# A change to a kernel

A Trainium2 kernel in raw Bass. Each change is traced through the code before it is run; then its result is given, and at the end why.

## The inputs

From the reference program:

~~~python
kernel_name = 'mk_vit_tower_cls_d1_tok_img1024_r4_7347ae'
~~~

The reference program's inputs, by name, type and shape:

~~~text
x: float32 [16, 3, 112, 112]
cls_tok: float32 [1, 1, 256]
L0_tok_W: float32 [256, 768]
L0_attn_Wq: float32 [256, 256]
L0_attn_bq: float32 [256]
L0_attn_Wk: float32 [256, 256]
L0_attn_bk: float32 [256]
L0_attn_Wv: float32 [256, 256]
L0_attn_bv: float32 [256]
L0_attn_Wo: float32 [256, 256]
L0_attn_bo: float32 [256]
L0_ffn_gate_w: float32 [16, 256]
L0_ffn_w_gate: float32 [16, 256, 128]
L0_ffn_w_up: float32 [16, 256, 128]
L0_ffn_w_down: float32 [16, 128, 256]
L0_ffn_ws_gate: float32 [256, 128]
L0_ffn_ws_up: float32 [256, 128]
L0_ffn_ws_down: float32 [128, 256]
~~~

## The kernel

This version passes the check below. Parts that the changes do not touch are left out, as marked.

~~~python
from contextlib import ExitStack
import concourse.bass as bass
from concourse import mybir
F32 = mybir.dt.float32
BF16 = mybir.dt.bfloat16
ALU = mybir.AluOpType
ACT = mybir.ActivationFunctionType
AX = mybir.AxisListType
P = 128
BATCH = 16
SEQ = 50
DIM = 256
KD = DIM // P
HEADS = 16
HD = DIM // HEADS
TILES = BATCH // 2
TT = 2 * SEQ
SECOND = 64
ROWS = SECOND + SEQ
TOKENS = BATCH * SEQ
PATCH_IN = 768
KP = PATCH_IN // P
KH = KP // 2
WARM = 12
EXPERTS = 16
NEXP = EXPERTS + 1
FF = 128
WEXP = KD * 2 * FF + DIM
PAIRS = HEADS // 2
GROUPS = P // (2 * HD)
VCOL = 2 * HD + 2
VHALF = PAIRS * (HD + 1)
HALF_TILES = TILES // 2
HALF = HALF_TILES * TT
EPS = 1e-5
LN_COUNT = DIM
SLOTS = P
EXTRA = (2 * TOKENS - EXPERTS) // SLOTS
PARTS = EXPERTS + EXTRA
STEPS = -(-TOKENS // SLOTS) - 1
WIDE = TILES * EXPERTS
COUNT_COLS = TT + P + WIDE
CHUNK_COLS = EXPERTS * STEPS + 2 * EXPERTS + 1
XBUF = 8
# ... lines 45 to 50 stand in the diff
def vit_block(nc, x_patches, w_patch, cls_rows, w_q, w_k, w_v, w_o, biases, bo_row,
              w_experts, w_route, c_rope, c_ident, c_mask, c_spread, c_kmask,
              c_iota, c_power, c_count, c_chunk, c_target, xg, yt, out):
    with ExitStack() as ctx:
        def sb(name, shape, dt=F32):
            return ctx.enter_context(nc.sbuf_tensor(name, shape, dt))
        def spare_of(tensor, first, width):
            return tensor[:, :, :].rearrange("p t d -> p (t d)")[:, first:first + width]
        def sem(name):
            return ctx.enter_context(nc.semaphore(name))
# ... lines 61 to 71 stand in the diff
        wexp = sb("wexp", [P, NEXP * WEXP])
        wroute = sb("wroute", [P, KD, EXPERTS])
        rope = sb("rope", [P, 2, SEQ])
        ident = sb("ident", [P, P])
# ... lines 76 to 80 left out
        iota = sb("iota", [TT, EXPERTS])
        power = sb("power", [TT, 1])
        h = sb("h", [TT, TILES, DIM])
        hb = sb("hb", [TT, TILES, DIM])
        stats = sb("stats", [TT, 6])
        mv = sb("mv", [TT, 2 * TILES, 2])
        ve = sb("ve", [TT, 2 * TILES])
        rstd = sb("rstd", [TT, 2 * TILES])
        hln = sb("hln", [TT, 2, DIM])
        hlnT = sb("hlnT", [P, KD, TILES, TT])
        early = sb("early", [P, KD * TOKENS + TILES * 2 * VHALF])
# ... lines 92 to 98 left out
        kf = sb("kf", [P, 2, HALF])
# ... lines 100 to 102 left out
        spare = xp[0:ROWS, :, :].rearrange("p t d -> p (t d)")
        shifted = spare[:, 0:2 * HEADS * SEQ].rearrange("p (n s) -> p n s", n=2)
        probs = spare[:, 2 * HEADS * SEQ:4 * HEADS * SEQ].rearrange("p (n s) -> p n s", n=2)
        probsT = sb("probsT", [TT, 2, PAIRS, ROWS])
        mx = sb("mx", [ROWS, HEADS])
# ... lines 108 to 114 stand in the diff
        sh_sg = spare_of(xp, 0, TOKENS)
# ... lines 116 to 123 stand in the diff
        count_f = sb("count_f", [TT, COUNT_COLS])
        count = sb("count", [TT, COUNT_COLS], BF16)
        chunk = sb("chunk", [TT, CHUNK_COLS])
        target = sb("target", [TT, 2, TILES])
        goal = sb("goal", [P, PARTS], U32)
        zero = sb("zero", [P, XROW])
# ... lines 130 to 144 stand in the diff
        one = sb("one", [TT, 2, TILES, EXPERTS])
        rtmp = sb("rtmp", [TT, TILES, EXPERTS])
        top = sb("top", [TT, 8, TILES])
# ... lines 148 to 158 left out
        v_in = [sem(f"v_in{i}") for i in range(2)]
        wexp_in = sem("wexp_in")
        tok_done = sem("tok_done")
        h_ready = sem("h_ready")
        hb_ready = sem("hb_ready")
        dve_step = sem("dve_step")
        ve_ready = sem("ve_ready")
        rstd_ready = sem("rstd_ready")
        hln_ready = sem("hln_ready")
        lnT_done = sem("lnT_done")
        hlnT_ready = sem("hlnT_ready")
        hlnQ_ready = sem("hlnQ_ready")
# ... lines 171 to 179 left out
        shift_done = sem("shift_done")
        exp_done = sem("exp_done")
        pt_done = sem("pt_done")
        ptev = sem("ptev")
# ... lines 184 to 186 left out
        attnT_ready = sem("attnT_ready")
        wo_done = sem("wo_done")
        h2_ready = sem("h2_ready")
        gate_done = sem("gate_done")
# ... lines 191 to 197 stand in the diff
        xg_filled = sem("xg_filled")
        count_ready = sem("count_ready")
        chosen_ready = sem("chosen_ready")
        rank_done = sem("rank_done")
        slot_ready = sem("slot_ready")
        part_ready = sem("part_ready")
        scattered = sem("scattered")
        sh_done = sem("sh_done")
        sh_silu = sem("sh_silu")
        sh_ready = sem("sh_ready")
# ... lines 208 to 219 left out
        y_out = [sem(f"y_out{i}") for i in range(YBUF)]
        back_in = [sem(f"back_in{t}") for t in range(TILES)]
        acc_ready = sem("acc_ready")
# ... lines 223 to 228 stand in the diff
        def _(sp):
            sp.dma_start(xp[:, 0, 0:KH * TT], x_patches[:, 0, 0:KH * TT]).then_inc(x0_in[0], 16)
            sp.dma_start(wp[:, KH:KP, :], w_patch[:, KH:KP, :]).then_inc(wp_in[1], 16)
            for t in range(1, TILES):
                sp.dma_start(xp[:, t, :], x_patches[:, t, :]).then_inc(x_in[t], 16)
            sp.dma_start(wq[:, :, :], w_q).then_inc(wqk_in, 16)
            sp.dma_start(wk[:, :, :], w_k).then_inc(wqk_in, 16)
            sp.dma_start(bias[:, :], biases).then_inc(small_in, 16)
            sp.dma_start(bo[:, :], bo_row.partition_broadcast(TT)).then_inc(small_in, 16)
# ... lines 238 to 249 left out
            sp.wait_ge(ones_ready, 1)
            for half in range(2):
                sp.wait_ge(v_ready, (half + 1) * HALF_TILES)
                for b in range(2):
                    for i in range(2):
                        sp.dma_start(vbd[i * SEQ:(i + 1) * SEQ, half * TILES + b:(half + 1) * TILES:2, i, :, :],
                                     v_rows[b * SEQ:(b + 1) * SEQ, half * HALF_TILES:(half + 1) * HALF_TILES, i, :, :]
                                     ).then_inc(v_in[half], 16)
            sp.dma_start(wexp[:, :], w_experts).then_inc(wexp_in, 16)
# ... lines 259 to 264 stand in the diff
                    sp.wait_ge(goal_ready, n - XBUF + 1)
                sp.dma_start(xrows[:, n % XBUF, :], xg[n * SLOTS:(n + 1) * SLOTS, :]).then_inc(x_rows_in[n % XBUF], 16)
            sp.wait_ge(scattered, 16 * 2 * TILES)
            for n in range(PARTS):
                load_rows(n)
            for b in range(YBUF):
                sp.wait_ge(y_out[b], 16 * len(range(b, PARTS, YBUF)))
            for t in range(TILES):
                sp.dma_start(back[:, t, :, :], yt[2 * t * TT:2 * (t + 1) * TT, :].rearrange("(p i) d -> p i d", i=2)
# ... lines 274 to 279 left out
        def _(pool):
# ... lines 281 to 284 left out
            def inverse_deviation(n):
                pool.wait_ge(ve_ready, n + 1)
                nc.gpsimd.tensor_tensor(rstd[:, n:n + 1], ve[:, n:n + 1], power[:, :], ALU.pow).then_inc(rstd_ready, 1)
            def times_cosine(j):
                pool.wait_ge(qb_ready, j + 1)
                cos = rope[:, 0:1, :].to_broadcast([P, HALF // SEQ, SEQ])
                nc.gpsimd.tensor_tensor(qc[:, j % 2, :].rearrange("p (b s) -> p b s", s=SEQ),
                                        qb[:, j % 2, :].rearrange("p (b s) -> p b s", s=SEQ),
                                        cos, ALU.mult).then_inc(qc_ready, 1)
            for n in range(TILES - 1):
                inverse_deviation(n)
# ... lines 296 to 298 left out
            inverse_deviation(TILES - 1)
            for j in range(2, 8):
                times_cosine(j)
# ... lines 302 to 325 stand in the diff
                nc.gpsimd.indirect_dma_start(
                    out=yt[:, :], out_offset=bass.IndirectOffsetOnAxis(ap=goal[:, n:n + 1], axis=0),
                    in_=yrows[:, n % YBUF, :], in_offset=None,
                    bounds_check=2 * TOKENS - 1, oob_is_err=False).then_inc(y_out[n % YBUF], 16)
        @block.scalar
        def _(act):
            act.dma_start(wp[:, 0:KH, :], w_patch[:, 0:KH, :]).then_inc(wp_in[0], 16)
            act.dma_start(xp[:, 0, KH * TT:KP * TT], x_patches[:, 0, KH * TT:KP * TT]).then_inc(x0_in[1], 16)
            act.dma_start(ident[:, :], c_ident).then_inc(ident_in, 16)
# ... lines 335 to 340 left out
            def biased(j):
# ... lines 342 to 344 left out
                nc.scalar.activation(qb[:, j % 2, :], score_ps[:, j % 2, 0:HALF], ACT.Identity,
                                     bias=bias[:, (j % 4):(j % 4) + 1]).then_inc(qb_ready, 1)
            def mask_keys(j):
                half, c = j // 4, (j % 4) // 2
# ... lines 349 to 391 left out
            def turned_probs(t):
                if t >= 2:
                    act.wait_ge(o_done, t - 1)
                for c in range(KD):
                    act.wait_ge(pt_done, 2 * t + c + 1)
                    nc.scalar.copy(probsT[:, t % 2, c * GROUPS:(c + 1) * GROUPS, :],
                                   bank[c][0:TT, 0:GROUPS * ROWS].rearrange("p (n q) -> p n q", n=GROUPS)).then_inc(ptev, 1)
            def turned_outs(t):
                act.wait_ge(ot_done, t + 1)
                for c in range(KD):
# ... lines 402 to 427 stand in the diff
                if n >= 3:
                    act.wait_ge(gu_done, n - 2)
                nc.scalar.copy(xT[:, n % 3, :, :],
                               bank[2 + n % 2][:, 0:KD * SLOTS].rearrange("p (c s) -> p c s", c=KD)).then_inc(xT_ready, 1)
            def gate_silu(n):
# ... lines 433 to 435 left out
                nc.scalar.activation(sg[:, n % 2, :], bank[n % 2][:, 0:FF], ACT.Silu).then_inc(silu_ready, 1)
# ... lines 437 to 448 left out
        def _(dve):
            steps = [0]
            def in_order(instruction):
                steps[0] += 1
                instruction.then_inc(dve_step, 1)
                dve.wait_ge(dve_step, steps[0])
            def statistics(n, rows):
                in_order(nc.vector.bn_stats(stats[:, :], rows))
                in_order(nc.vector.bn_aggr(mv[:, n, :], stats[:, :]))
# ... lines 458 to 467 stand in the diff
            dve.wait_ge(cls_in, 32)
            def embedded(t):
                dve.wait_ge(tok_done, t + 1)
                nc.vector.tensor_tensor(h[:, t, :], bank[t % 2][0:TT, 0:DIM], cls[:, :], ALU.add).then_inc(h_ready, 1)
                dve.wait_ge(h_ready, t + 1)
                statistics(t, h[:, t, :])
            def rotate(j):
                half, c, keys = j // 4, (j % 4) // 2, j % 2
# ... lines 476 to 506 left out
            def shift(t):
                dve.wait_ge(s_done, t + 1)
                in_order(nc.vector.tensor_reduce(mx[:, :].rearrange("p (g s) -> p g s", g=GROUPS), tile_scores(),
                                                 AX.X, ALU.max))
                if t >= 2:
                    dve.wait_ge(exp_done, t - 1)
                nc.vector.tensor_tensor(
                    shifted[:, t % 2, :].rearrange("p (g s k) -> p g s k", g=GROUPS, k=SEQ), tile_scores(),
                    mx[:, :].rearrange("p (g s o) -> p g s o", g=GROUPS, o=1).to_broadcast([ROWS, GROUPS, 4, SEQ]),
                    ALU.subtract).then_inc(shift_done, 1)
            def normalised_outs(t):
                dve.wait_ge(o_done, t + 1)
                outs = bank[2][0:ROWS, 0:PAIRS * VCOL].rearrange("p (n i v) -> p n i v", n=PAIRS, i=2)
                in_order(nc.vector.reciprocal(rinv[:, :].rearrange("p (n i) -> p n i", i=2), outs[:, :, :, HD]))
                if t >= 2:
                    dve.wait_ge(ot_done, t - 1)
                nc.vector.tensor_tensor(
                    attn[:, t % 2, :].rearrange("p (n i d) -> p n i d", i=2, d=HD),
# ... lines 525 to 596 stand in the diff
            for i in range(2):
                in_order(nc.vector.tensor_tensor(top[:, 6 + i, :], top[:, i, :], top[:, 5, :], ALU.mult))
                in_order(nc.vector.tensor_scalar_mul(top[:, 6 + i, :], top[:, 6 + i, :], 2.5))
            for t in range(TILES):
                dve.wait_ge(sh_y_done, t + 1)
                nc.vector.tensor_tensor(h[:, t, :], h[:, t, :], score_ps[0:TT, 3 * (t % 2), 0:DIM],
                                        ALU.add).then_inc(sh_acc, 1)
# ... lines 604 to 614 left out
            for s in range(-2, PARTS):
# ... lines 616 to 619 left out
                if s >= 0:
# ... lines 621 to 623 left out
                    nc.vector.tensor_copy(yrows[:, s % YBUF, :], score_ps[:, s % 2, 0:DIM]).then_inc(y_ready, 1)
            dve.wait_ge(sh_acc, TILES)
            for t in range(TILES):
                dve.wait_ge(back_in[t], 16)
                for i in range(2):
                    nc.vector.scalar_tensor_tensor(h[:, t, :], back[:, t, i, :], top[:, 6 + i, t:t + 1], h[:, t, :],
                                                   ALU.mult, ALU.add).then_inc(acc_ready, 1)
# ... lines 631 to 646 stand in the diff
            for i in range(WARM):
                nc.tensor.matmul(bank[3][:, :], warm[:, 0:P], warm[:, :], start=True, stop=True)
            def patches(t):
# ... lines 650 to 653 left out
                for k in range(KP):
# ... lines 655 to 657 left out
                    last = nc.tensor.matmul(bank[t % 2][0:TT, 0:DIM], xp[:, t, k * TT:(k + 1) * TT], wp[:, k, :],
                                            start=(k == 0), stop=(k == KP - 1))
                last.then_inc(tok_done, 1)
            def project(j):
                half, c, w = j // 4, (j % 4) // 2, (wq, wk)[j % 2]
# ... lines 663 to 665 left out
                for k in range(KD):
                    last = nc.tensor.matmul(score_ps[:, j % 2, 0:HALF], w[:, k, c * P:(c + 1) * P],
# ... lines 668 to 706 left out
            def scores(t):
# ... lines 708 to 715 left out
                for c in range(KD):
                    for b in range(2):
                        for g in range(GROUPS):
                            rows = slice(2 * HD * g, 2 * HD * (g + 1))
                            last = nc.tensor.matmul(
                                score_ps[b * SECOND:b * SECOND + SEQ, g, c * 2 * SEQ:(c + 1) * 2 * SEQ],
                                qT[rows, c, t, b * SEQ:(b + 1) * SEQ], kM[rows, c, :, t, b * SEQ:(b + 1) * SEQ],
                                start=False, stop=True, skip_group_check=True)
                last.then_inc(s_done, 1)
            scores(0)
            def probs_turn(t):
                pe.wait_ge(exp_done, t + 1)
# ... lines 728 to 733 stand in the diff
                                                   probs[:, t % 2, col:col + 2 * SEQ], ident[0:ROWS, 0:ROWS])
                    last.then_inc(pt_done, 1)
            def weighted_values(t):
                pe.wait_ge(ptev, 2 * t + 2)
                if t % HALF_TILES == 0:
                    pe.wait_ge(v_in[t // HALF_TILES], 64)
                if t >= 1:
                    pe.wait_ge(o_ready, t)
                for n in range(PAIRS):
                    for b in range(2):
                        width = SECOND if b == 0 else SEQ
                        last = nc.tensor.matmul(bank[2][b * SECOND:b * SECOND + width, n * VCOL:(n + 1) * VCOL],
                                                probsT[:, t % 2, n, b * SECOND:b * SECOND + width],
                                                vbd[:, 2 * t + b, :, n, :], start=True, stop=True)
                last.then_inc(o_done, 1)
            def outs_turn(t):
# ... lines 750 to 816 stand in the diff
                    pe.wait_ge(sh_acc, t - 1)
                col = shared + KD * 2 * FF
                nc.tensor.matmul(score_ps[0:TT, 3 * (t % 2), 0:DIM], sh_act[:, t * TT:(t + 1) * TT],
                                 wexp[:, col:col + DIM], start=True, stop=True).then_inc(sh_y_done, 1)
            pe.wait_ge(part_ready, 1)
            first_col = [pe.value_load(part[j:j + 1, 0:1], min_val=0, max_val=EXPERTS * WEXP) for j in range(EXTRA)]
            def rows_turn(n):
# ... lines 824 to 826 left out
                for c in range(KD):
                    last = nc.tensor.transpose(bank[2 + n % 2][:, c * SLOTS:(c + 1) * SLOTS],
                                               xrows[:, n % XBUF, c * P:(c + 1) * P], ident[:, :])
                last.then_inc(xT_done, 1)
            def gate_up(n):
# ... lines 832 to 834 left out
                if n < EXPERTS:
                    for o in range(2):
                        for k in range(KD):
                            col = n * WEXP + k * 2 * FF + o * FF
# ... lines 839 to 879 left out
    rows = np.zeros((BATCH, SEQ, PATCH_IN), np.float32)
# ... lines 881 to 890 left out
    gate = np.concatenate([f("L0_ffn_w_gate"), f("L0_ffn_ws_gate")[None]]).reshape(NEXP, KD, P, FF)
# ... lines 892 to 938 left out
    xg = nc.dram_tensor("xg", (PARTS * SLOTS, XROW), F32).ap()
# ... lines 940 to 943 left out
~~~

## The check

Each version is built for the chip and then run in the instruction-level simulator with its race detector on. The run must end, and the outputs must be finite and agree with the reference within bounds. A version can fail by a data race, a semaphore race, a deadlock, NaN or inf, wrong values, a read of memory that it has not written, or a refusal by the build. The simulator fills memory that was never written with NaN and refuses most reads of bytes that still belong to an earlier tile. The race detector takes semaphore waits and drains, with what follows from them, as order. Queue order serves between TensorE's matmuls and transposes, except in the row-tile case below; on another engine it does not order a compute instruction's write after an earlier compute instruction's read, whatever the distance. It also counts as data races, when nothing orders them, two engines on one PSUM bank and 32-partition quadrant, reads included; two matmuls from different row tiles of one tiling mode into one bank and quadrant; and two Pool instructions in which different Q7 cores both read or both write the same 16 partitions, the cores being counted from each operand's start partition. A wait on an engine's compute instruction covers its earlier compute instructions. Most reads of SBUF or PSUM bytes last written under another tensor's name are refused, padding included.

## Change 1, to the kernel above

~~~diff
--- before.py
+++ after.py
@@ -45,6 +45,8 @@
 YBUF = 4
 XROW = DIM + 1
 NOWHERE = 4.0 * TOKENS
+GROUP = ((0, 4), (4, TILES))
+BY_ACT = TILES - 2
 I32 = mybir.dt.int32
 U32 = mybir.dt.uint32
 SWAP = [(i // HD) * HD + (i + HD // 2) % HD for i in range(32)]
@@ -61,11 +63,10 @@
         bank = [ctx.enter_context(nc.psum_tensor(f"bank{i}", [P, 512], F32)) for i in range(4)]
         score_ps = ctx.enter_context(nc.psum_tensor("score_ps", [P, GROUPS, 512], F32))
         xp = sb("xp", [P, TILES, KP * TT])
-        wp = sb("wp", [P, KP, DIM])
+        weights = sb("weights", [P, KP + 3 * KD, DIM])
+        wp = weights[:, 0:KP, :]
+        wq, wk, wv = (weights[:, KP + n * KD:KP + (n + 1) * KD, :] for n in range(3))
         cls = sb("cls", [TT, DIM])
-        wq = sb("wq", [P, KD, DIM])
-        wk = sb("wk", [P, KD, DIM])
-        wv = sb("wv", [P, KD, DIM])
         wo = sb("wo", [P, KD, DIM])
         bias = sb("bias", [P, 6])
         bo = sb("bo", [TT, DIM])
@@ -108,7 +109,8 @@
         rinv = sb("rinv", [ROWS, HEADS])
         attn = sb("attn", [ROWS, 2, DIM])
         attnT = sb("attnT", [P, KD, TILES, TT])
-        hlnA = spare_of(xp, 2 * TOKENS, TILES * XROW)[0:TT, :].rearrange("p (t d) -> p t d", d=XROW)
+        hlnA = early[0:TT, 0:TILES * XROW].rearrange("p (t d) -> p t d", d=XROW)
+        hlnB = weights[:, :, :].rearrange("p k d -> p (k d)")[0:TT, 0:TILES * XROW].rearrange("p (t d) -> p t d", d=XROW)
         sg = qb[:, 0, 0:2 * FF].rearrange("p (n f) -> p n f", n=2)
         act_rows = qc[:, 0, 0:2 * FF].rearrange("p (n f) -> p n f", n=2)
         actT = qs[:, 0, 0:3 * SLOTS].rearrange("p (n s) -> p n s", n=3)
@@ -116,8 +118,7 @@
         sh_act = spare_of(xp, TOKENS, TOKENS)
         xrows = kM[:, :, :, :, :].rearrange("p c i t s -> p (c i t s)")[:, 0:XBUF * XROW].rearrange(
             "p (n d) -> p n d", d=XROW)
-        xT = early[:, 0:3 * KD * SLOTS].rearrange("p (n c s) -> p n c s", n=3, c=KD)
-        hlnB = early[0:TT, 3 * KD * SLOTS:3 * KD * SLOTS + TILES * XROW].rearrange("p (t d) -> p t d", d=XROW)
+        xT = spare_of(xp, 2 * TOKENS, 3 * KD * SLOTS).rearrange("p (n c s) -> p n c s", n=3, c=KD)
         yrows = qT[:, :, :, :].rearrange("p c t s -> p (c t s)")[:, 0:YBUF * DIM].rearrange("p (n d) -> p n d", d=DIM)
         back = vbd[:, :, :, :, :].rearrange("p b i n v -> p (b i n v)")[:, 0:2 * TILES * DIM].rearrange(
             "p (t i d) -> p t i d", i=2, t=TILES)
@@ -130,15 +131,18 @@
         warm = sb("warm", [P, 512], BF16)
         chosen = sb("chosen", [TT, TILES, EXPERTS], BF16)
         more = sb("more", [TT, EXPERTS, STEPS])
-        extra = sb("extra", [TT, EXPERTS])
-        through = sb("through", [TT, EXPERTS])
-        move = sb("move", [TT, EXPERTS])
+        extra = sb("extra", [TT, 3, EXPERTS])
+        through = sb("through", [TT, 3, EXPERTS])
+        move = sb("move", [TT, 2, EXPERTS])
+        limit = sb("limit", [TT, EXPERTS])
+        late = sb("late", [TT, TILES, EXPERTS])
+        shiftm = sb("shiftm", [TT, TILES])
         moved = sb("moved", [TT, TILES, EXPERTS])
         picks = sb("picks", [TT, 2, TILES, EXPERTS])
         slot_f = sb("slot_f", [TT, 2 * TILES])
         slot = sb("slot", [TT, 2 * TILES], U32)
-        passed = sb("passed", [EXTRA, EXPERTS])
-        part_f = sb("part_f", [EXTRA, 1])
+        passed = sb("passed", [EXTRA, 2, EXPERTS])
+        part_f = sb("part_f", [EXTRA, 3])
         part = sb("part", [EXTRA, 1], I32)
         ge = sb("ge", [TT, TILES, EXPERTS])
         gs = sb("gs", [TT, TILES, EXPERTS])
@@ -191,7 +195,10 @@
         gexp_ready = sem("gexp_ready")
         count_in = sem("count_in")
         target_in = sem("target_in")
-        second_ready = sem("second_ready")
+        second_in = sem("second_in")
+        row_act = sem("row_act")
+        row_dve = sem("row_dve")
+        offset_ready = sem("offset_ready")
         tagged = sem("tagged")
         goal_ready = sem("goal_ready")
         zero_ready = sem("zero_ready")
@@ -223,6 +230,13 @@
         out_done = sem("out_done")
         block = ctx.enter_context(nc.Block())
         lnT_ps = [bank[2], bank[3]]
+        def wait_rows(engine, t):
+            if t < BY_ACT:
+                engine.wait_ge(row_act, t + 1)
+            else:
+                engine.wait_ge(row_dve, t - BY_ACT + 1)
+        def shared_ps(half, o):
+            return (score_ps[:, 0, :], score_ps[:, 3, :], bank[0], bank[1])[2 * half + o]
         def tile_scores():
             return score_ps[0:ROWS, :, 0:4 * SEQ].rearrange("p g (s k) -> p g s k", k=SEQ)
         @block.sync
@@ -259,6 +273,9 @@
             sp.wait_ge(zero_ready, 2)
             sp.dma_start(xg.rearrange("(p n) d -> p n d", p=P),
                          zero[:, :].rearrange("p (o d) -> p o d", o=1).to_broadcast([P, PARTS, XROW])).then_inc(xg_filled, 16)
+            for t in range(TILES):
+                wait_rows(sp, t)
+                sp.dma_start(hlnB[:, t, 0:DIM], hlnA[:, t, 0:DIM]).then_inc(second_in, 16)
             def load_rows(n):
                 if n >= XBUF:
                     sp.wait_ge(xT_done, n - XBUF + 1)
@@ -302,24 +319,30 @@
             pool.wait_ge(h_ready, TILES)
             for t in range(TILES):
                 nc.gpsimd.tensor_tensor(hb[:, t, :], h[:, t, :], bo[:, :], ALU.add).then_inc(hb_ready, 1)
-            for n in range(TILES, 2 * TILES):
-                pool.wait_ge(ve_ready, n + 1)
-                nc.gpsimd.tensor_tensor(rstd[:, n:n + 1], ve[:, n:n + 1], power[:, :], ALU.pow).then_inc(rstd_ready, 1)
+            for t in range(TILES):
+                inverse_deviation(TILES + t)
+                if t < BY_ACT:
+                    pool.wait_ge(rstd_ready, TILES + t + 1)
+                    nc.gpsimd.scalar_tensor_tensor(
+                        shiftm[:, t:t + 1], mv[:, TILES + t, 0:1], -1.0, rstd[:, TILES + t:TILES + t + 1],
+                        ALU.mult, ALU.mult).then_inc(offset_ready, 1)
             pool.wait_ge(target_in, 16)
-            pool.wait_ge(attnT_ready, KD * TILES)
+            for half in range(2):
+                pool.wait_ge(v_in[half], 64)
             nc.gpsimd.tensor_copy(hlnA[:, :, DIM], target[:, 0, :]).then_inc(tagged, 1)
             nc.gpsimd.tensor_copy(hlnB[:, :, DIM], target[:, 1, :]).then_inc(tagged, 1)
             pool.wait_ge(tagged, 2)
-            pool.wait_ge(hln_ready, 2 * TILES)
-            pool.wait_ge(second_ready, TILES)
             pool.wait_ge(xg_filled, 16)
-            pool.wait_ge(slot_ready, 1)
-            for t in range(TILES):
-                for i in range(2):
-                    k = i * TILES + t
-                    nc.gpsimd.indirect_dma_start(
-                        out=xg[:, :], out_offset=bass.IndirectOffsetOnAxis(ap=slot[:, k:k + 1], axis=0),
-                        in_=(hlnA, hlnB)[i][:, t, :], in_offset=None).then_inc(scattered, 16)
+            for g, (first_tile, end_tile) in enumerate(GROUP):
+                pool.wait_ge(slot_ready, g + 1)
+                for t in range(first_tile, end_tile):
+                    wait_rows(pool, t)
+                    pool.wait_ge(second_in, 16 * (t + 1))
+                    for i in range(2):
+                        k = i * TILES + t
+                        nc.gpsimd.indirect_dma_start(
+                            out=xg[:, :], out_offset=bass.IndirectOffsetOnAxis(ap=slot[:, k:k + 1], axis=0),
+                            in_=(hlnA, hlnB)[i][:, t, :], in_offset=None).then_inc(scattered, 16)
             for n in range(PARTS):
                 pool.wait_ge(goal_ready, n + 1)
                 pool.wait_ge(y_ready, n + 1)
@@ -402,26 +425,34 @@
                     src = bank[3][:, c * P:(c + 1) * P].rearrange("p (b s) -> p b s", b=2)[:, :, 0:SEQ]
                     nc.scalar.activation(attnT[:, c, t, :].rearrange("p (b s) -> p b s", b=2), src, ACT.Identity,
                                          bias=bias[:, 4 + c:5 + c]).then_inc(attnT_ready, 1)
+            def normal_rows(t):
+                act.wait_ge(offset_ready, t + 1)
+                nc.scalar.activation(hlnA[:, t, 0:DIM], h[:, t, :], ACT.Identity, bias=shiftm[:, t:t + 1],
+                                     scale=rstd[:, TILES + t:TILES + t + 1]).then_inc(row_act, 1)
+            def turned_normals(t):
+                act.wait_ge(lnT_done, TILES + t + 1)
+                nc.scalar.copy(hlnT[:, :, t, :],
+                               bank[1][:, 0:KD * TT].rearrange("p (c s) -> p c s", c=KD)).then_inc(hlnT_ready, 1)
+            def gate_exponentials(t):
+                act.wait_ge(gate_done, t + 1)
+                nc.scalar.activation(ge[:, t, :], bank[3][0:TT, 0:EXPERTS], ACT.Exp, scale=-1.0).then_inc(gexp_ready, 1)
             exponentials(0)
-            for t in range(TILES + 2):
+            for t in range(TILES + 4):
+                if 3 <= t < BY_ACT + 3:
+                    normal_rows(t - 3)
                 if t < TILES:
                     turned_probs(t)
+                if 2 <= t < TILES + 2:
+                    turned_outs(t - 2)
                 if t + 1 < TILES:
                     exponentials(t + 1)
-                if t >= 2:
-                    turned_outs(t - 2)
-            for t in range(TILES):
-                act.wait_ge(lnT_done, TILES + t + 1)
-                nc.scalar.copy(hlnT[:, :, t, :],
-                               lnT_ps[t % 2][:, 0:KD * TT].rearrange("p (c s) -> p c s", c=KD)).then_inc(hlnT_ready, 1)
-                act.wait_ge(hln_ready, TILES + t + 1)
-                nc.scalar.copy(hlnB[:, t, 0:DIM], hlnA[:, t, 0:DIM]).then_inc(second_ready, 1)
-            act.wait_ge(gate_done, TILES)
-            nc.scalar.activation(ge[:, :, :].rearrange("p t e -> p (t e)"), score_ps[0:TT, 0, 0:TILES * EXPERTS],
-                                 ACT.Exp, scale=-1.0).then_inc(gexp_ready, 1)
+                if 4 <= t:
+                    gate_exponentials(t - 4)
+                if 3 <= t < TILES + 3:
+                    turned_normals(t - 3)
             for half in range(2):
                 act.wait_ge(sh_done, half + 1)
-                nc.scalar.activation(sh_sg[:, half * HALF:(half + 1) * HALF], bank[2 * half][:, 0:HALF],
+                nc.scalar.activation(sh_sg[:, half * HALF:(half + 1) * HALF], shared_ps(half, 0)[:, 0:HALF],
                                      ACT.Silu).then_inc(sh_silu, 1)
             def rows_over(n):
                 act.wait_ge(xT_done, n + 1)
@@ -458,10 +489,9 @@
                 nc.vector.tensor_scalar_add(ve[:, n:n + 1], mv[:, n, 1:2], EPS).then_inc(ve_ready, 1)
             def normalise(n, t):
                 dve.wait_ge(rstd_ready, n + 1)
-                if 2 <= n < TILES:
+                if n >= 2:
                     dve.wait_ge(lnT_done, n - 1)
-                rows = hln[:, t % 2, :] if n < TILES else hlnA[:, t, 0:DIM]
-                nc.vector.tensor_scalar(rows, h[:, t, :], mv[:, n, 0:1], rstd[:, n:n + 1],
+                nc.vector.tensor_scalar(hln[:, t % 2, :], h[:, t, :], mv[:, n, 0:1], rstd[:, n:n + 1],
                                         ALU.subtract, ALU.mult).then_inc(hln_ready, 1)
             nc.vector.memset(warm[:, :], 0.0).then_inc(warm_ready, 1)
             nc.vector.memset(vbd[:, :, :, :, :], 0.0).then_inc(vbd_cleared, 1)
@@ -525,72 +555,116 @@
                     outs[:, :, :, 0:HD],
                     rinv[:, :].rearrange("p (n i o) -> p n i o", i=2, o=1).to_broadcast([ROWS, PAIRS, 2, HD]),
                     ALU.mult).then_inc(o_ready, 1)
-            shift(0)
-            for t in range(TILES + 1):
-                if t + 1 < TILES:
-                    shift(t + 1)
-                if t >= 1:
-                    normalised_outs(t - 1)
-            dve.wait_ge(hb_ready, TILES)
-            for t in range(TILES + 1):
-                if t < TILES:
-                    dve.wait_ge(wo_done, t + 1)
-                    nc.vector.tensor_tensor(h[:, t, :], bank[t % 2][0:TT, 0:DIM], hb[:, t, :], ALU.add).then_inc(h2_ready, 1)
-                    dve.wait_ge(h2_ready, t + 1)
-                    statistics(TILES + t, h[:, t, :])
-                if t >= 1:
-                    normalise(TILES + t - 1, t - 1)
-            dve.wait_ge(gexp_ready, 1)
-            in_order(nc.vector.tensor_scalar_add(ge[:, :, :], ge[:, :, :], 1.0))
-            in_order(nc.vector.reciprocal(gs[:, :, :], ge[:, :, :]))
-            wide = [TT, TILES, EXPERTS]
-            def column(i):
-                return top[:, i, :].rearrange("p (t o) -> p t o", o=1).to_broadcast(wide)
-            iotas = iota[:, :].rearrange("p (o e) -> p o e", o=1).to_broadcast(wide)
-            def choose(i):
-                in_order(nc.vector.tensor_reduce(top[:, i, :], gs[:, :, :], AX.X, ALU.max))
-                in_order(nc.vector.tensor_tensor(rtmp[:, :, :], gs[:, :, :], column(i), ALU.is_equal))
-                in_order(nc.vector.tensor_tensor(rtmp[:, :, :], rtmp[:, :, :], iotas, ALU.mult))
-                in_order(nc.vector.tensor_reduce(top[:, i + 2, :], rtmp[:, :, :], AX.X, ALU.min))
-                in_order(nc.vector.tensor_tensor(one[:, i, :, :], iotas, column(i + 2), ALU.is_equal))
-            choose(0)
-            in_order(nc.vector.scalar_tensor_tensor(gs[:, :, :], one[:, 0, :, :], -4.0, gs[:, :, :], ALU.mult, ALU.add))
-            choose(1)
-            nc.vector.tensor_tensor(chosen[:, :, :], one[:, 0, :, :], one[:, 1, :, :], ALU.add).then_inc(chosen_ready, 1)
-            def shared_act(half):
-                dve.wait_ge(sh_silu, half + 1)
-                cols = slice(half * HALF, (half + 1) * HALF)
-                nc.vector.tensor_tensor(sh_act[:, cols], sh_sg[:, cols], bank[2 * half + 1][:, 0:HALF],
-                                        ALU.mult).then_inc(sh_ready, 1)
-            shared_act(0)
-            dve.wait_ge(rank_done, 1)
-            totals = score_ps[0:TT, 2, 0:EXPERTS].rearrange("p (e o) -> p e o", o=1)
+            def residual(t):
+                if t == 0:
+                    dve.wait_ge(hb_ready, TILES)
+                dve.wait_ge(wo_done, t + 1)
+                nc.vector.tensor_tensor(h[:, t, :], bank[0][0:TT, 0:DIM], hb[:, t, :], ALU.add).then_inc(h2_ready, 1)
+                dve.wait_ge(h2_ready, t + 1)
+                statistics(TILES + t, h[:, t, :])
+            def normal_rows(t):
+                dve.wait_ge(rstd_ready, TILES + t + 1)
+                nc.vector.tensor_scalar(hlnA[:, t, 0:DIM], h[:, t, :], mv[:, TILES + t, 0:1],
+                                        rstd[:, TILES + t:TILES + t + 1], ALU.subtract, ALU.mult).then_inc(row_dve, 1)
+            def select(g):
+                tiles = slice(*GROUP[g])
+                wide = [TT, GROUP[g][1] - GROUP[g][0], EXPERTS]
+                def column(i):
+                    return top[:, i, tiles].rearrange("p (t o) -> p t o", o=1).to_broadcast(wide)
+                iotas = iota[:, :].rearrange("p (o e) -> p o e", o=1).to_broadcast(wide)
+                def choose(i):
+                    in_order(nc.vector.tensor_reduce(top[:, i, tiles], gs[:, tiles, :], AX.X, ALU.max))
+                    in_order(nc.vector.tensor_tensor(rtmp[:, tiles, :], gs[:, tiles, :], column(i), ALU.is_equal))
+                    in_order(nc.vector.tensor_tensor(rtmp[:, tiles, :], rtmp[:, tiles, :], iotas, ALU.mult))
+                    in_order(nc.vector.tensor_reduce(top[:, i + 2, tiles], rtmp[:, tiles, :], AX.X, ALU.min))
+                    in_order(nc.vector.tensor_tensor(one[:, i, tiles, :], iotas, column(i + 2), ALU.is_equal))
+                dve.wait_ge(gexp_ready, GROUP[g][1])
+                in_order(nc.vector.tensor_scalar_add(ge[:, tiles, :], ge[:, tiles, :], 1.0))
+                in_order(nc.vector.reciprocal(gs[:, tiles, :], ge[:, tiles, :]))
+                choose(0)
+                in_order(nc.vector.scalar_tensor_tensor(gs[:, tiles, :], one[:, 0, tiles, :], -4.0, gs[:, tiles, :],
+                                                        ALU.mult, ALU.add))
+                choose(1)
+                nc.vector.tensor_tensor(chosen[:, tiles, :], one[:, 0, tiles, :], one[:, 1, tiles, :],
+                                        ALU.add).then_inc(chosen_ready, 1)
             bounds = chunk[:, 0:EXPERTS * STEPS].rearrange("p (e c) -> p e c", e=EXPERTS)
             ones16 = chunk[:, EXPERTS * STEPS:EXPERTS * STEPS + EXPERTS]
             first = chunk[:, EXPERTS * STEPS + EXPERTS:EXPERTS * STEPS + 2 * EXPERTS]
             number = chunk[0:EXTRA, CHUNK_COLS - 1:CHUNK_COLS]
-            in_order(nc.vector.tensor_tensor(more[:, :, :], totals.to_broadcast([TT, EXPERTS, STEPS]), bounds, ALU.is_gt))
-            in_order(nc.vector.tensor_reduce(extra[:, :], more[:, :, :], AX.X, ALU.add))
-            in_order(nc.vector.tensor_tensor_scan(through[:, :], ones16, extra[:, :], 0.0, ALU.mult, ALU.add))
-            in_order(nc.vector.tensor_tensor(move[:, :], through[:, :], extra[:, :], ALU.subtract))
-            in_order(nc.vector.scalar_tensor_tensor(move[:, :], move[:, :], float(SLOTS), first, ALU.mult, ALU.add))
-            ranks = score_ps[0:TT, 1, 0:WIDE].rearrange("p (t e) -> p t e", t=TILES)
-            homes = score_ps[0:TT, 1, WIDE:2 * WIDE].rearrange("p (t e) -> p t e", t=TILES)
-            in_order(nc.vector.scalar_tensor_tensor(
-                moved[:, :, :], ranks, float(SLOTS),
-                move[:, :].rearrange("p (o e) -> p o e", o=1).to_broadcast([TT, TILES, EXPERTS]), ALU.is_ge, ALU.mult))
-            in_order(nc.vector.tensor_tensor(moved[:, :, :], homes, moved[:, :, :], ALU.add))
-            in_order(nc.vector.tensor_tensor(
-                picks[:, :, :, :],
-                moved[:, :, :].rearrange("p (o t) e -> p o t e", o=1).to_broadcast([TT, 2, TILES, EXPERTS]),
-                one[:, :, :, :], ALU.mult))
-            in_order(nc.vector.tensor_reduce(slot_f[:, :].rearrange("p (i t) -> p i t", i=2), picks[:, :, :, :],
-                                             AX.X, ALU.add))
-            nc.vector.tensor_copy(slot[:, :], slot_f[:, :]).then_inc(slot_ready, 1)
+            def slots(g):
+                tiles, n = slice(*GROUP[g]), GROUP[g][1] - GROUP[g][0]
+                wide = [TT, n, EXPERTS]
+                dve.wait_ge(rank_done, g + 1)
+                totals = score_ps[0:TT, 2, g * EXPERTS:(g + 1) * EXPERTS].rearrange("p (e o) -> p e o", o=1)
+                in_order(nc.vector.tensor_tensor(more[:, :, :], totals.to_broadcast([TT, EXPERTS, STEPS]), bounds, ALU.is_gt))
+                in_order(nc.vector.tensor_reduce(extra[:, g, :], more[:, :, :], AX.X, ALU.add))
+                if g == 1:
+                    in_order(nc.vector.tensor_tensor(extra[:, 2, :], extra[:, 1, :], extra[:, 0, :], ALU.subtract))
+                added = extra[:, 2 * g, :]
+                before = through[:, 2 * g, :]
+                in_order(nc.vector.tensor_tensor_scan(before, ones16, added, 0.0, ALU.mult, ALU.add))
+                if g == 0:
+                    in_order(nc.vector.tensor_tensor(move[:, 0, :], before, added, ALU.subtract))
+                    in_order(nc.vector.scalar_tensor_tensor(move[:, 0, :], move[:, 0, :], float(SLOTS), first, ALU.mult, ALU.add))
+                else:
+                    in_order(nc.vector.tensor_tensor(move[:, 1, :], before, added, ALU.subtract))
+                    in_order(nc.vector.tensor_tensor(move[:, 1, :], move[:, 1, :], through[:, 0, :], ALU.subtract))
+                    in_order(nc.vector.tensor_scalar(move[:, 1, :], move[:, 1, :], through[:, 0, EXPERTS - 1:EXPERTS],
+                                                     float(SLOTS), ALU.add, ALU.mult))
+                def per_expert(row):
+                    return row.rearrange("p (o e) -> p o e", o=1).to_broadcast(wide)
+                ranks, homes = (score_ps[0:TT, 1, col:col + n * EXPERTS].rearrange("p (t e) -> p t e", t=n)
+                                for col in (g * WIDE, g * WIDE + n * EXPERTS))
+                in_order(nc.vector.scalar_tensor_tensor(moved[:, tiles, :], ranks, float(SLOTS), per_expert(move[:, 0, :]),
+                                                        ALU.is_ge, ALU.mult))
+                if g == 1:
+                    in_order(nc.vector.tensor_tensor(late[:, tiles, :], ranks, per_expert(limit[:, :]), ALU.is_ge))
+                    in_order(nc.vector.tensor_tensor(late[:, tiles, :], late[:, tiles, :], per_expert(move[:, 1, :]), ALU.mult))
+                    in_order(nc.vector.tensor_tensor(moved[:, tiles, :], moved[:, tiles, :], late[:, tiles, :], ALU.add))
+                in_order(nc.vector.tensor_tensor(moved[:, tiles, :], homes, moved[:, tiles, :], ALU.add))
+                in_order(nc.vector.tensor_tensor(
+                    picks[:, :, tiles, :],
+                    moved[:, tiles, :].rearrange("p (o t) e -> p o t e", o=1).to_broadcast([TT, 2, n, EXPERTS]),
+                    one[:, :, tiles, :], ALU.mult))
+                in_order(nc.vector.tensor_reduce(slot_f[:, :].rearrange("p (i t) -> p i t", i=2)[:, :, tiles],
+                                                 picks[:, :, tiles, :], AX.X, ALU.add))
+                nc.vector.tensor_copy(slot[:, :].rearrange("p (i t) -> p i t", i=2)[:, :, tiles],
+                                      slot_f[:, :].rearrange("p (i t) -> p i t", i=2)[:, :, tiles]).then_inc(slot_ready, 1)
+                if g == 0:
+                    in_order(nc.vector.tensor_scalar(limit[:, :], added, float(SLOTS), float(SLOTS), ALU.mult, ALU.add))
+                else:
+                    in_order(nc.vector.tensor_scalar(through[:, 1, :], before, through[:, 0, EXPERTS - 1:EXPERTS], None, ALU.add))
+            shift(0)
+            for t in range(TILES + 2):
+                if t + 1 < TILES:
+                    shift(t + 1)
+                if t - 3 >= BY_ACT:
+                    normal_rows(t - 3)
+                if t == TILES:
+                    select(0)
+                if t == TILES + 1:
+                    slots(0)
+                if 1 <= t <= TILES:
+                    normalised_outs(t - 1)
+                if t >= 2:
+                    residual(t - 2)
+            normal_rows(TILES - 1)
+            select(1)
+            def shared_act(half):
+                dve.wait_ge(sh_silu, half + 1)
+                cols = slice(half * HALF, (half + 1) * HALF)
+                nc.vector.tensor_tensor(sh_act[:, cols], sh_sg[:, cols], shared_ps(half, 1)[:, 0:HALF],
+                                        ALU.mult).then_inc(sh_ready, 1)
+            shared_act(0)
+            slots(1)
             shared_act(1)
-            in_order(nc.vector.tensor_scalar(passed[:, :], through[0:EXTRA, :], number, float(WEXP), ALU.is_le, ALU.mult))
-            in_order(nc.vector.tensor_reduce(part_f[:, :], passed[:, :], AX.X, ALU.add))
-            nc.vector.tensor_copy(part[:, :], part_f[:, :]).then_inc(part_ready, 1)
+            in_order(nc.vector.tensor_scalar(passed[:, :, :], through[0:EXTRA, 0:2, :], number, float(WEXP),
+                                             ALU.is_le, ALU.mult))
+            in_order(nc.vector.tensor_reduce(part_f[:, 0:1], passed[:, :, :].rearrange("p g e -> p (g e)"), AX.X, ALU.add))
+            in_order(nc.vector.tensor_scalar(part_f[:, 1:2], through[0:EXTRA, 0, EXPERTS - 1:EXPERTS], number,
+                                             -float(EXPERTS * WEXP), ALU.is_le, ALU.mult))
+            in_order(nc.vector.tensor_tensor(part_f[:, 2:3], part_f[:, 0:1], part_f[:, 1:2], ALU.add))
+            nc.vector.tensor_copy(part[:, :], part_f[:, 2:3]).then_inc(part_ready, 1)
             in_order(nc.vector.tensor_tensor(top[:, 4, :], top[:, 0, :], top[:, 1, :], ALU.add))
             in_order(nc.vector.tensor_scalar_add(top[:, 4, :], top[:, 4, :], 1e-20))
             in_order(nc.vector.reciprocal(top[:, 5, :], top[:, 4, :]))
@@ -631,16 +705,12 @@
                     dve.wait_ge(acc_ready, 2 * t + i + 1)
         @block.tensor
         def _(pe):
-            def transposes(n):
-                t = n % TILES
-                pe.wait_ge(hln_ready, n + 1)
-                if n >= TILES + 2:
-                    pe.wait_ge(hlnT_ready, n - TILES - 1)
-                elif 2 <= n < TILES:
-                    pe.wait_ge(hlnQ_ready, n - 1)
-                rows = hln[:, t % 2, :] if n < TILES else hlnA[:, t, :]
+            def transposes(t):
+                pe.wait_ge(hln_ready, t + 1)
+                if t >= 2:
+                    pe.wait_ge(hlnQ_ready, t - 1)
                 for c in range(KD):
-                    last = nc.tensor.transpose(lnT_ps[t % 2][:, c * TT:(c + 1) * TT], rows[:, c * P:(c + 1) * P],
+                    last = nc.tensor.transpose(lnT_ps[t % 2][:, c * TT:(c + 1) * TT], hln[:, t % 2, c * P:(c + 1) * P],
                                                ident[0:TT, 0:TT])
                 last.then_inc(lnT_done, 1)
             pe.wait_ge(warm_ready, 1)
@@ -728,6 +798,10 @@
                 for c in range(KD):
                     if t >= 1:
                         pe.wait_ge(ptev, 2 * (t - 1) + c + 1)
+                    if t >= 3 and c == 0:
+                        pe.wait_ge(h2_ready, t - 2)
+                    if t >= 4 and c == 1:
+                        pe.wait_ge(hlnT_ready, t - 3)
                     for g in range(GROUPS):
                         col = (g * KD + c) * 2 * SEQ
                         last = nc.tensor.transpose(bank[c][0:TT, g * ROWS:(g + 1) * ROWS],
@@ -750,67 +824,99 @@
                 pe.wait_ge(o_ready, t + 1)
                 if t >= 1:
                     pe.wait_ge(attnT_ready, KD * t)
+                if t >= 3:
+                    pe.wait_ge(gexp_ready, t - 2)
                 for c in range(KD):
                     last = nc.tensor.transpose(bank[3][:, c * P:c * P + ROWS], attn[:, t % 2, c * P:(c + 1) * P],
                                                ident[0:ROWS, 0:ROWS])
                 last.then_inc(ot_done, 1)
-            for t in range(TILES + 2):
+            def outward(t):
+                pe.wait_ge(attnT_ready, KD * (t + 1))
+                if t + 2 < TILES:
+                    pe.wait_ge(ptev, 2 * (t + 2) + 1)
+                if t >= 1:
+                    pe.wait_ge(h2_ready, t)
+                for k in range(KD):
+                    last = nc.tensor.matmul(bank[0][0:TT, 0:DIM], attnT[:, k, t, :], wo[:, k, :],
+                                            start=(k == 0), stop=(k == KD - 1))
+                last.then_inc(wo_done, 1)
+            def normals_turn(t):
+                wait_rows(pe, t)
+                if t + 3 < TILES:
+                    pe.wait_ge(ptev, 2 * (t + 3) + 2)
+                if t >= 1:
+                    pe.wait_ge(hlnT_ready, t)
+                for c in range(KD):
+                    last = nc.tensor.transpose(bank[1][:, c * TT:(c + 1) * TT], hlnA[:, t, c * P:(c + 1) * P],
+                                               ident[0:TT, 0:TT])
+                last.then_inc(lnT_done, 1)
+            def gate(t):
+                pe.wait_ge(hlnT_ready, t + 1)
+                pe.wait_ge(attnT_ready, KD * min(t + 3, TILES))
+                if t >= 1:
+                    pe.wait_ge(gexp_ready, t)
+                for k in range(KD):
+                    last = nc.tensor.matmul(bank[3][0:TT, 0:EXPERTS], hlnT[:, k, t, :],
+                                            wroute[:, k, :], start=(k == 0), stop=(k == KD - 1))
+                last.then_inc(gate_done, 1)
+            shared = EXPERTS * WEXP
+            def shared_gate_up(half):
+                if half == 0:
+                    pe.wait_ge(wexp_in, 16)
+                    pe.wait_ge(shift_done, TILES)
+                else:
+                    pe.wait_ge(h2_ready, TILES)
+                pe.wait_ge(hlnT_ready, (half + 1) * HALF_TILES)
+                for o in range(2):
+                    for k in range(KD):
+                        col = shared + k * 2 * FF + o * FF
+                        last = nc.tensor.matmul(shared_ps(half, o)[:, 0:HALF], wexp[:, col:col + FF],
+                                                hlnT[:, k, half * HALF_TILES:(half + 1) * HALF_TILES, :],
+                                                start=(k == 0), stop=(k == KD - 1))
+                last.then_inc(sh_done, 1)
+            def rank(g):
+                first_tile, end_tile = GROUP[g]
+                n = end_tile - first_tile
+                pe.wait_ge(chosen_ready, g + 1)
+                if g == 0:
+                    pe.wait_ge(count_ready, 1)
+                before, ones = count[:, 0:TT], count[:, TT:TT + P]
+                base = count[0:1, TT + P:TT + P + n * EXPERTS]
+                for o in range(2):
+                    col, end = g * WIDE + o * n * EXPERTS, g * WIDE + (o + 1) * n * EXPERTS
+                    nc.tensor.matmul(score_ps[0:TT, 1, col:end], before, chosen[:, first_tile:end_tile, :],
+                                     start=(o == 0), stop=False, skip_group_check=True)
+                    for d in range(1, end_tile):
+                        to = max(first_tile, d)
+                        nc.tensor.matmul(score_ps[0:TT, 1, col + (to - first_tile) * EXPERTS:end], ones[:, 0:TT],
+                                         chosen[:, to - d:end_tile - d, :], start=False, stop=True, skip_group_check=True)
+                nc.tensor.matmul(score_ps[0:TT, 1, g * WIDE + n * EXPERTS:g * WIDE + 2 * n * EXPERTS], ones[0:1, 0:TT], base,
+                                 start=False, stop=True, skip_group_check=True)
+                for t in range(end_tile):
+                    last = nc.tensor.matmul(score_ps[0:TT, 2, g * EXPERTS:(g + 1) * EXPERTS], ones[:, 0:TT], chosen[:, t, :],
+                                            start=(t == 0), stop=(t == end_tile - 1))
+                last.then_inc(rank_done, 1)
+            for t in range(TILES + 4):
                 if t + 1 < TILES:
                     scores(t + 1)
                 if t < TILES:
                     probs_turn(t)
-                if t >= 2:
+                if 2 <= t < TILES + 2:
                     outs_turn(t - 2)
                 if 1 <= t <= TILES:
                     weighted_values(t - 1)
-            def gate(t):
-                pe.wait_ge(hlnT_ready, t + 1)
-                for k in range(KD):
-                    last = nc.tensor.matmul(score_ps[0:TT, 0, t * EXPERTS:(t + 1) * EXPERTS], hlnT[:, k, t, :],
-                                            wroute[:, k, :], start=(k == 0), stop=(k == KD - 1))
-                last.then_inc(gate_done, 1)
-            pe.wait_ge(attnT_ready, KD * TILES)
-            for t in range(TILES + 3):
-                if t < TILES:
-                    if t >= 2:
-                        pe.wait_ge(h2_ready, t - 1)
-                    for k in range(KD):
-                        last = nc.tensor.matmul(bank[t % 2][0:TT, 0:DIM], attnT[:, k, t, :], wo[:, k, :],
-                                                start=(k == 0), stop=(k == KD - 1))
-                    last.then_inc(wo_done, 1)
                 if 2 <= t < TILES + 2:
-                    transposes(TILES + t - 2)
-                if t >= 3:
-                    gate(t - 3)
-            pe.wait_ge(wexp_in, 16)
-            pe.wait_ge(gexp_ready, 1)
-            pe.wait_ge(h2_ready, TILES)
-            pe.wait_ge(hlnT_ready, TILES)
-            shared = EXPERTS * WEXP
-            for half in range(2):
-                for o in range(2):
-                    for k in range(KD):
-                        col = shared + k * 2 * FF + o * FF
-                        last = nc.tensor.matmul(bank[2 * half + o][:, 0:HALF], wexp[:, col:col + FF],
-                                                hlnT[:, k, half * HALF_TILES:(half + 1) * HALF_TILES, :],
-                                                start=(k == 0), stop=(k == KD - 1))
-                last.then_inc(sh_done, 1)
-            pe.wait_ge(chosen_ready, 1)
-            pe.wait_ge(count_ready, 1)
-            before, ones, base = count[:, 0:TT], count[:, TT:TT + P], count[0:1, TT + P:TT + P + WIDE]
-            for o in range(2):
-                col = o * WIDE
-                nc.tensor.matmul(score_ps[0:TT, 1, col:col + WIDE], before, chosen[:, :, :], start=(o == 0), stop=False,
-                                 skip_group_check=True)
-                for d in range(1, TILES):
-                    nc.tensor.matmul(score_ps[0:TT, 1, col + d * EXPERTS:col + WIDE], ones[:, 0:TT],
-                                     chosen[:, 0:TILES - d, :], start=False, stop=True, skip_group_check=True)
-            nc.tensor.matmul(score_ps[0:TT, 1, WIDE:2 * WIDE], ones[0:1, 0:TT], base, start=False, stop=True,
-                             skip_group_check=True)
-            for t in range(TILES):
-                last = nc.tensor.matmul(score_ps[0:TT, 2, 0:EXPERTS], ones[:, 0:TT], chosen[:, t, :],
-                                        start=(t == 0), stop=(t == TILES - 1))
-            last.then_inc(rank_done, 1)
+                    outward(t - 2)
+                if t == TILES + 2:
+                    shared_gate_up(0)
+                if t >= 4:
+                    gate(t - 4)
+                if 3 <= t < TILES + 3:
+                    normals_turn(t - 3)
+                if t == TILES:
+                    rank(0)
+            shared_gate_up(1)
+            rank(1)
             for t in range(TILES):
                 pe.wait_ge(sh_ready, 1 + t // HALF_TILES)
                 if t >= 2:
~~~

### Trace

1. The diff, in order.
 - Constants: `GROUP = ((0,4),(4,8))`, `BY_ACT = 6`.
 - `wp, wq, wk, wv` become views of one `weights` tensor. `hlnA` moves to `early`, `hlnB` to `weights`, `xT` to the `xp` spare from column 1600.
 - `extra`, `through`, `move`, `passed`, `part_f` widen; `limit`, `late`, `shiftm` are new.
 - Semaphores: `second_ready` goes; `second_in`, `row_act`, `row_dve`, `offset_ready` arrive.
 - SP: eight DMAs `hlnA -> hlnB`, each `.then_inc(second_in, 16)`.
 - Pool: `shiftm`, tags after `v_in`, scatters in two groups.
 - ACT and DVE: second norm, gate and routing are interleaved with attention.
 - PE: `outward` on bank 0, `normals_turn` on bank 1, `gate` on bank 3, `shared_gate_up` on score banks 0 and 3 and then banks 0 and 1, `rank(g)` on score banks 1 and 2.

2. Space. `weights` holds 12*256 = 3072 columns, the sum of its four parts. `hlnB` needs 8*257 = 2056. `early` has 1600 + 16*136 = 3776 columns, so `hlnA` fits. `xT` ends at 2368 of 4800. Growth from the new small tensors is a few hundred floats at most.

3. Is `early` still live when `hlnA` is written? `normal_rows(0)` follows `offset_ready`, which follows `rstd`, `ve`, `residual(0)` and `wo_done`, hence PE's `weighted_values(0)` with its `v_in[0]` wait. The layout of `early` is left out. With the 1600 columns first, tile 6 (columns 1542 to 1797) is the first to reach `v_rows`. With `v_rows` first (272 columns a tile), tile 4 is the first to reach half 1. In either case `weighted_values(4)` has by then waited `v_in[1]`. The chain covers both layouts.

4. `hlnB` over `wp`, `wq` and eight columns of `wk`: their readers are early PE projections. SP waits a row semaphore that follows `wo_done`. Pool's tag copies come after `inverse_deviation(15)`. Both follow those reads.

5. Bank 0. `probs_turn(3)` waits `h2_ready >= 1`, the read of `outward(0)`. `outward(0)` waits `ptev >= 5`, the evacuation of c=0 for tile 2. `outward(5)` waits 15; tiles 6 and 7 need no more. Bank 1: `probs_turn(4)` c=1 waits `hlnT_ready >= 1`; `normals_turn(0)` waits `ptev >= 8`, tile 3 complete. Bank 3: `outs_turn(3)` waits `gexp_ready >= 1`; `gate(0)` waits `attnT_ready >= 6`, three turned tiles. These alternations close.

6. Score banks. `rank(0)` waits `chosen_ready >= 1`, which DVE gives after `shift(7)`. `shared_gate_up(0)` waits `shift_done >= 8`. `rank(1)` clears the bits of bank 1 with its `start`, but `slots(0)` finished reading before `select(1)` signalled. Half 1 on banks 0 and 1 waits `h2_ready` 8 and `hlnT_ready` 8. Later `gate_up` writes to banks 0 and 1 follow PE's `sh_ready >= 2` wait. Banks 2 and 3 are free through `o_ready` 8 and `gexp_ready` 8 (the latter through `chosen_ready` 2).

7. Deadlock? DVE at t=8 runs `select(0)`, needing `gexp_ready` 4. ACT gives this at t=7, from PE `gate(3)` at t=7. That gate needs `attnT_ready` 12, from `turned_outs(5)` placed before `gate_exponentials(3)` in the same ACT trip. PE at t=8 ends in `rank(0)`; DVE at t=9 first gives `row_dve` 1, then waits `rank_done` 1, then runs `residual(7)`. PE at t=9 needs `h2_ready` 7, given at DVE t=8. PE at t=10 waits `row_dve` 2, given after DVE's loop. No cycle.

8. Routing arithmetic. A group 1 rank at or above `(extra0+1)*128` must start at total0 plus the preceding new chunks. The shift relative to move 0 is total0 + through2 - extra2 - through0, times 128, exactly `move[:, 1, :]`. In `rank(1)`, d=7 gives `to=7`: output columns from col+48, one tile wide, and `chosen[:, 0:1]`; shapes agree. For `part`, j below total0 counts only group 0. At or above it, 16 from group 0 is cancelled by `-float(EXPERTS * WEXP)`. Values hold.

9. `sh_sg` and `xT` overlay `shifted` and `probs`. ACT's first such write follows `sh_done`, after PE waited `exp_done` 8. `xT` is written after `xT_done`, later than every `probs` transpose. No gap here.

10. The new copies. SP runs `wait_rows(sp, t)` and then `sp.dma_start(hlnB[:, t, 0:DIM], hlnA[:, t, 0:DIM]).then_inc(second_in, 16)`. Nothing makes SP wait for copy t before copy t+1. Pool runs `pool.wait_ge(second_in, 16 * (t + 1))` for t=0, 1, 2 and so on. Can anything other than copy 0 meet 16?

11. Copy 0 is issued at `row_act` 1, copy 1 at `row_act` 2, copy 2 at 3. Pool reaches the first wait after `slot_ready` 1, which depends on rank and gate work and on no completion of a copy. Copies 0 to 3, and possibly more, may therefore be in flight. The Trainium skill (DMA: Bandwidth & Descriptors) says completion is not FIFO per issuing engine, and that two in-flight DMAs sharing one semaphore let a partial wait pass before the earlier one has landed. So 16 can be parts of both, while tile 0 of `hlnB` is still incomplete.

12. Does another line order the copies? `row_act` is only the producer of their source. `xg_filled` belongs to a DMA issued before them. `tagged` concerns column 256. None waits on `second_in` between issues. The only wait that all eight copies must meet together is the last, 128; waits 16 to 112 are open. By contrast, printed staged transfers use one semaphore per slot or tile: `x_rows_in[n % XBUF]`, `back_in[t]`, `y_out[b]`. `scattered` is waited only at its full 256.

13. The consequence is also a possible stale read of `hlnB` by the scatter, but the wait itself is the ambiguous point and is met first. In a usual timing the values would be right, since copies are spaced by a tile of attention work.

14. Weighing: bank handoffs, aliasing, routing values and the wait graph close. The one open place is `second_in`, shared by unordered DMAs and waited at partial counts. It does not depend on a rare schedule for detection, only on SP issuing without a wait. The forecast is a semaphore race at Pool's wait for 16 or the ones after it. The remaining doubt is whether the detector takes copies from one queue as ordered.

Verdict before the run: it fails with a semaphore race (chance of passing: 24 in 100).

### Result

The version was refused by the build.

~~~text
ValueError: I-256: Engine Pool is invalid for TensorScalarPtr instruction. Must be DVE. A scalar_tensor_tensor runs only on the Vector engine (DVE), and the compiler refuses the program. Use nc.vector.scalar_tensor_tensor
  line 1047, in kernel: vit_block(nc, *args, xg, yt, out)
  line 296, in vit_block: @block.gpsimd
  line 326, in _: nc.gpsimd.scalar_tensor_tensor(
~~~

## Trying a fix

The message says that `nc.gpsimd.scalar_tensor_tensor` is refused on Pool: this form runs only on DVE. The change added it in Pool's loop, giving `shiftm` as mean times -1.0 times `rstd`. No other printed Pool line uses it. A repair must supply the product before `offset_ready`. DVE already holds the mean before `ve_ready`, which Pool waits, so DVE can store the negated mean and Pool can multiply by `rstd` with its printed `tensor_tensor`. The refusal also hid the fault of steps 10 to 12: copies 0 and 1 can be in flight together, and either can feed Pool's wait for 16 on `second_in`. Each copy needs its own semaphore, as `back_in[t]` has.

~~~diff
--- before.py
+++ after.py
@@ -196,5 +196,5 @@
         count_in = sem("count_in")
         target_in = sem("target_in")
-        second_in = sem("second_in")
+        second_in = [sem(f"second_in{t}") for t in range(TILES)]
         row_act = sem("row_act")
         row_dve = sem("row_dve")
@@ -276,5 +276,5 @@
             for t in range(TILES):
                 wait_rows(sp, t)
-                sp.dma_start(hlnB[:, t, 0:DIM], hlnA[:, t, 0:DIM]).then_inc(second_in, 16)
+                sp.dma_start(hlnB[:, t, 0:DIM], hlnA[:, t, 0:DIM]).then_inc(second_in[t], 16)
             def load_rows(n):
                 if n >= XBUF:
@@ -324,7 +324,6 @@
                 if t < BY_ACT:
                     pool.wait_ge(rstd_ready, TILES + t + 1)
-                    nc.gpsimd.scalar_tensor_tensor(
-                        shiftm[:, t:t + 1], mv[:, TILES + t, 0:1], -1.0, rstd[:, TILES + t:TILES + t + 1],
-                        ALU.mult, ALU.mult).then_inc(offset_ready, 1)
+                    nc.gpsimd.tensor_tensor(shiftm[:, t:t + 1], shiftm[:, t:t + 1], rstd[:, TILES + t:TILES + t + 1],
+                                            ALU.mult).then_inc(offset_ready, 1)
             pool.wait_ge(target_in, 16)
             for half in range(2):
@@ -338,5 +337,5 @@
                 for t in range(first_tile, end_tile):
                     wait_rows(pool, t)
-                    pool.wait_ge(second_in, 16 * (t + 1))
+                    pool.wait_ge(second_in[t], 16)
                     for i in range(2):
                         k = i * TILES + t
@@ -487,4 +486,6 @@
                 in_order(nc.vector.bn_stats(stats[:, :], rows))
                 in_order(nc.vector.bn_aggr(mv[:, n, :], stats[:, :]))
+                if TILES <= n < TILES + BY_ACT:
+                    in_order(nc.vector.tensor_scalar_mul(shiftm[:, n - TILES:n - TILES + 1], mv[:, n, 0:1], -1.0))
                 nc.vector.tensor_scalar_add(ve[:, n:n + 1], mv[:, n, 1:2], EPS).then_inc(ve_ready, 1)
             def normalise(n, t):
~~~

Pool now issues only a `tensor_tensor` form it already uses. Its `ve_ready` wait covers the negated mean, its `rstd_ready` wait covers the other factor, and the value is unchanged. Each wait on `second_in[t]` can be met by its own copy alone. The patch adds seven semaphores, and the full count is not printed. The larger risk is a further build refusal or race in the much reordered routing code, though its bank handoffs and wait graph trace clean. Chance of passing: 66 in 100.

The patched version passed the check.

The run confirms that the program builds without the Pool form and passes, though the patched version was not run on a chip. It cures the refusal at the cost of six more DVE instructions, each waited for by `in_order`. The `second_in` race was never reported, and that hunk was not tested alone. The try's "Each copy needs its own semaphore" is too strict: one semaphore would also do if SP waited for each copy's full count before it issued the next, because each later increment would then be ordered after the ones that Pool's wait counts.

## Why change 1 failed

The deciding rule comes from the build's message: the instruction form with two tensors and a scalar between them runs only on the Vector engine. The first trip of Pool's loop, t = 0, already emits it, since 0 < `BY_ACT` = 6, so no schedule or value matters. Before the change nothing needed this product: DVE's `normalise` subtracted the mean and multiplied by `rstd` in one `nc.vector.tensor_scalar`.

On a chip. The build refuses this version, so no program exists and nothing reaches a chip.

The trace in hindsight. No step tested whether the new Pool instruction is legal. Step 1 reduces it to "Pool: `shiftm`", and step 3 uses `offset_ready` only as a link in an order chain, so the engine was assumed to accept the instruction. The printed code gives a warning but no proof: the other `scalar_tensor_tensor` calls are all on `nc.vector`, while Pool's printed compute is `tensor_tensor` and `tensor_copy`.

Steps 10 to 12 reason soundly about a second fault, the shared `second_in`. The patched version does not have it, because each copy there has its own semaphore. What the detector would report on the shared one was not run. Step 14 went wrong in its forecast of the result, since a build refusal precedes any race.

To carry over. When a change puts a new instruction on Pool, check that the engine accepts that instruction form before tracing order; here `scalar_tensor_tensor` was refused there, while `tensor_tensor` on a mean that DVE had already negated built.
